# Start-up and first projection reordered: mean, first hi part, KV weight split, weight and score schedules

A Trainium2 kernel in raw Bass, reviewed for correctness before it was run.

## The reference

~~~python
import numpy as np
import jax
import jax.numpy as jnp
def _softmax(x, axis=-1):
    return jax.nn.softmax(x, axis=axis)
def _gelu(x):
    return jax.nn.gelu(x, approximate=True)
def _silu(x):
    return jax.nn.silu(x)
def _sigmoid(x):
    return jax.nn.sigmoid(x)
def _layernorm(x, axis=-1, eps=1e-05):
    m = jnp.mean(x, axis=axis, keepdims=True)
    v = jnp.var(x, axis=axis, keepdims=True)
    return (x - m) / jnp.sqrt(v + eps)
def _scatter_add(tgt, idx, src, axis=0):
    return tgt.at[idx].add(src)
def _segment_sum(src, seg, n):
    return jax.ops.segment_sum(src, seg, n)
kernel_name = 'mk_seq_preln_d1_jaxref_r4_3ef11b'
def setup_inputs(seed: int=0):
    np.random.seed(seed)
    _w = jnp.asarray
    def _L0_attn_setup():
        import jax, jax.numpy as jnp
        import numpy as np
        HIDDEN = 1024
        NUM_HEADS = 32
        HEAD_DIM = HIDDEN // NUM_HEADS
        B, S = (2, 256)
        def _alibi_slopes(n):
            start = 2.0 ** (-2.0 ** (-(np.log2(n) - 3)))
            return np.array([start ** (i + 1) for i in range(n)], dtype=np.float32)
        key = jax.random.key(seed)
        k1, k2, k3, k4 = jax.random.split(key, 4)
        hidden_states = jax.random.normal(k1, (B, S, HIDDEN), jnp.float32)
        Wq = jax.random.normal(k2, (HIDDEN, HIDDEN), jnp.float32) * 0.02
        Wkv = jax.random.normal(k3, (HIDDEN, 2 * HEAD_DIM), jnp.float32) * 0.02
        Wo = jax.random.normal(k4, (HIDDEN, HIDDEN), jnp.float32) * 0.02
        return {'hidden_states': hidden_states, 'Wq': Wq, 'Wkv': Wkv, 'Wo': Wo}
    _L0_attn_in = _L0_attn_setup()
    def _L0_ffn_setup():
        import jax, jax.numpy as jnp
        import numpy as np
        IN_FEATURES = 1024
        def _dequantize(qweight, scale, zero_point):
            N, K_packed = qweight.shape
            groups = K_packed // 3
            p = qweight.reshape(N, groups, 3)
            v0 = p[:, :, 0] & 63
            v1 = p[:, :, 0] >> 6 & 63
            v2 = p[:, :, 1] & 63
            v3 = p[:, :, 2] & 63
            unpacked = jnp.stack([v0, v1, v2, v3], axis=2).reshape(N, groups * 4)
            unpacked = unpacked[:, :IN_FEATURES]
            return (unpacked.astype(jnp.float32) - zero_point) * scale
        key = jax.random.key(seed)
        k1, k2, k3, k4, k5 = jax.random.split(key, 5)
        x = jax.random.normal(k1, (8, 512, 1024), dtype=jnp.float32)
        qweight = jax.random.randint(k2, (1024, 768), 0, 1024, dtype=jnp.int32)
        weight_scale = jax.random.uniform(k3, (1024, 1), dtype=jnp.float32) * 0.02 + 0.001
        weight_zero_point = jax.random.uniform(k4, (1024, 1), dtype=jnp.float32) * 63.0
        bias = jax.random.normal(k5, (1024,), dtype=jnp.float32)
        return {'x': x, 'qweight': qweight, 'weight_scale': weight_scale, 'weight_zero_point': weight_zero_point, 'bias': bias}
    _L0_ffn_in = _L0_ffn_setup()
    _d = {'L0_attn_hidden_states': _L0_attn_in['hidden_states'], 'L0_attn_Wq': _L0_attn_in['Wq'], 'L0_attn_Wkv': _L0_attn_in['Wkv'], 'L0_attn_Wo': _L0_attn_in['Wo'], 'L0_ffn_qweight': _L0_ffn_in['qweight'], 'L0_ffn_weight_scale': _L0_ffn_in['weight_scale'], 'L0_ffn_weight_zero_point': _L0_ffn_in['weight_zero_point'], 'L0_ffn_bias': _L0_ffn_in['bias']}
    _x0 = _d['L0_attn_hidden_states']
    _d['L0_attn_hidden_states'] = jax.random.normal(jax.random.fold_in(jax.random.key(seed), 1), (4, 512, 1024), dtype=_x0.dtype)
    del _x0
    return _d
def reference(L0_attn_hidden_states, L0_attn_Wq, L0_attn_Wkv, L0_attn_Wo, L0_ffn_qweight, L0_ffn_weight_scale, L0_ffn_weight_zero_point, L0_ffn_bias):
    def _L0_attn_ref(hidden_states, Wq, Wkv, Wo):
        import jax, jax.numpy as jnp
        import numpy as np
        HIDDEN = 1024
        NUM_HEADS = 32
        HEAD_DIM = HIDDEN // NUM_HEADS
        B, S = (2, 256)
        def _alibi_slopes(n):
            start = 2.0 ** (-2.0 ** (-(np.log2(n) - 3)))
            return np.array([start ** (i + 1) for i in range(n)], dtype=np.float32)
        b, s, h = hidden_states.shape
        scale = HEAD_DIM ** (-0.5)
        q = (hidden_states @ Wq).reshape(b, s, NUM_HEADS, HEAD_DIM)
        kv = hidden_states @ Wkv
        k, v = (kv[..., :HEAD_DIM], kv[..., HEAD_DIM:])
        scores = jnp.einsum('bqhd,bkd->bhqk', q, k) * scale
        pos = jnp.arange(s)
        slopes = jnp.asarray(_alibi_slopes(NUM_HEADS))
        bias = slopes[:, None, None] * (pos[None, None, :] - pos[None, :, None]).astype(jnp.float32)
        causal = pos[None, :] <= pos[:, None]
        scores = jnp.where(causal[None, None], scores + bias[None], -jnp.inf)
        attn = jax.nn.softmax(scores, axis=-1)
        out = jnp.einsum('bhqk,bkd->bqhd', attn, v).reshape(b, s, h)
        return out @ Wo
    def _L0_ffn_ref(x, qweight, weight_scale, weight_zero_point, bias):
        import jax, jax.numpy as jnp
        import numpy as np
        IN_FEATURES = 1024
        def _dequantize(qweight, scale, zero_point):
            N, K_packed = qweight.shape
            groups = K_packed // 3
            p = qweight.reshape(N, groups, 3)
            v0 = p[:, :, 0] & 63
            v1 = p[:, :, 0] >> 6 & 63
            v2 = p[:, :, 1] & 63
            v3 = p[:, :, 2] & 63
            unpacked = jnp.stack([v0, v1, v2, v3], axis=2).reshape(N, groups * 4)
            unpacked = unpacked[:, :IN_FEATURES]
            return (unpacked.astype(jnp.float32) - zero_point) * scale
        w = _dequantize(qweight, weight_scale, weight_zero_point)
        return jnp.einsum('bsk,nk->bsn', x, w) + bias
    x = L0_attn_hidden_states
    x = x + _L0_attn_ref(_layernorm(x, axis=-1), L0_attn_Wq, L0_attn_Wkv, L0_attn_Wo)
    x = x + _L0_ffn_ref(_layernorm(x, axis=-1), L0_ffn_qweight, L0_ffn_weight_scale, L0_ffn_weight_zero_point, L0_ffn_bias)
    return x
_drawn_inputs = setup_inputs
def setup_inputs(seed=0):
    import zlib
    import numpy as np
    out = dict(_drawn_inputs(seed))
    spreads = {}
    factors = {}
    for name, (base, spread) in spreads.items():
        noise = np.random.default_rng([zlib.crc32(name.encode()), seed]).standard_normal(out[name].shape)
        drawn = base * np.exp(spread * noise) if base else spread * noise
        out[name] = jnp.asarray(drawn.astype(out[name].dtype))
    for name, factor in factors.items():
        out[name] = (out[name] * factor).astype(out[name].dtype)
    return out
~~~

## The kernel before

This version passed the check below.

Parts that the change does not touch are left out, as marked.

~~~python
from contextlib import ExitStack
import concourse.bass as bass
import numpy as np
from concourse import mybir
ALU = mybir.AluOpType
ACT = mybir.ActivationFunctionType
F32 = mybir.dt.float32
F32R = mybir.dt.float32r
BF16 = mybir.dt.bfloat16
I32 = mybir.dt.int32
P = 128
B, S, D = 4, 512, 1024
HEADS, HD = 32, 32
ROWS = B * S
CK = D // P
TPB = S // P
TILES = ROWS // P
GROUPS = HEADS // 4
EPS = 1e-5
LOWEST = -3.0e38
ABOVE = 40.0
SCALE = float(HD) ** -0.5
R_BIAS, R_MAX, R_END = 96, 98, 100
KB_LEN = tuple(S - P * kb for kb in range(4))
PT_COLS = sum(KB_LEN)
ADD_AT = 0
PT_AT = (384, 896, 1280, 1536)
PT_ROW = 1664
UNITS = tuple((kb, j, 1) for kb in (0, 1) for j in range(4)) + ((2, 0, 2), (2, 2, 2), (3, 0, 4))
NU = len(UNITS)
TURN_AT = 2
RING = NU + 1
UNITS_TO = (4, 8, 10, 11)
STEPS = GROUPS * B
HEADS_ALL = 4 * STEPS
AHEAD = 8
HALVES = 2 * CK
# ... lines 38 to 41 left out
def layer(nc, x, x_t, wq, wkv, wo, qweight_t, rows, kpos, slopes, out_t, qh_d, ql_d, ext_d, wi_d, inv_d, o_d, st_d):
    ctx = ExitStack()
    with ctx:
        def sem(name):
            return ctx.enter_context(nc.semaphore(name))
        def tensors(stack, side="left"):
            def sb(name, shape, dt=F32):
                return stack.enter_context(nc.sbuf_tensor(name, shape, dt, side=side))
# ... lines 50 to 118 left out
        p_s = ctx.enter_context(nc.psum_tensor("p_s", [P, 3, S], F32))
        p_st = ctx.enter_context(nc.psum_tensor("p_st", [P, 3, S], F32))
        p_o2 = ctx.enter_context(nc.psum_tensor("p_o2", [P, 2, S], F32))
# ... lines 122 to 166 left out
        acc_done, pr_hi, pr_lo, summed = (sem(n) for n in ("acc_done", "pr_hi", "pr_lo", "summed"))
        centred, y_hi, y_lo, squared, sq_added = (sem(n) for n in ("centred", "y_hi", "y_lo", "squared", "sq_added"))
        ys_raw, dev_done, rstd_done, ysn_done = (sem(n) for n in ("ys_raw", "dev_done", "rstd_done", "ysn_done"))
        offset_done, pre_done, res_done = sem("offset_done"), sem("pre_done"), sem("res_done")
        stored = [[sem(f"stored{i}{h}") for h in range(2)] for i in range(2)]
        LASTB = B - 1
        BY_ACT = (6, 7, 4, 5) + tuple(range(2 * TPB, TILES))
        IN_ORDER = tuple(range(TPB)) + BY_ACT
        APART = {6: qi[:, :].bitcast(F32), 7: qw[:, :].bitcast(F32)}
        CENTRE = {4: (0, 1), 5: (2, 3), 6: (4, 5), 7: (6, 7)}
        TURN_M = (2, 3, 3)
        UNPACK = {2: 0, 6: 1}
        EARLY = {3: 0, 4: 8, 5: 16, 6: 24}
        x_rows = x.rearrange("b s d -> (b s) d")
        xt_v = x_t.rearrange("(c p) n -> p c n", p=P)
        wq_v = wq.rearrange("(c p) n -> p c n", p=P)
        qw_v = qweight_t.rearrange("(a p j) n -> a j p n", a=2, j=3)
        st_v = st_d.rearrange("b (i p) -> b i p", p=P)
        wi_v = wi_d.rearrange("m p e n -> p m e n")
        pair = (qt[:, 0, :], qt[:, 1, :], mean_b[:, :], rstd_b[:, 1, :])
        LATER = {3: (8, 9), 4: (10, 11), 6: (12, 13)}
        WQ_ORDER = [u for c in range(CK) for u in (c,) + LATER.get(c, ())] + [14, 15]
        wo_v = wo.rearrange("(c p) n -> p c n", p=P)
        PHASES = (("o", 0), ("o", 1), ("f", 0), ("o", 2), ("f", 1), ("o", 3), ("f", 2), ("f", 3))
        MEAN, YSUM, SQUARES = range(3)
        SPILL_AT = (0, P, 3 * P, 6 * P)
        BANK, BANK_AT = (0, 0, 1, 2), (0, P, 0, 0)
        BANK_LAST = (1, 1, 2, 3)
        def xt(b, low):
            return (xt0 if b % 2 == 0 else xt1)[:, CK * low:CK * low + CK, :]
        def x_tile(T):
            return APART[T] if T in APART else xin[:, T % 3, :]
        def x_landed(T):
            if T in APART:
                return x_apart[T % 2], 16
            return x_in[T % 3], 16 * sum(i % 3 == T % 3 and i not in APART for i in range(T + 1))
        def bank(n):
            return n % 5 if n <= CK * LASTB else (n - CK * LASTB - 1) % 2
# ... lines 205 to 219 left out
        def tile_at(kind, t, m):
            return CK * PHASES.index((kind, t)) + m
        def o_part(k, low):
            return (o_b if k // CK == 1 else o_a)[:, k % CK, low, :]
        def y_part(t, m, low):
            return o_a[:, m, low, :] if t == B - 1 else (yl if low else yh)[:, m, :]
        def x2_part(t, m):
# ... lines 227 to 249 left out
        def _(sp):
# ... lines 251 to 254 left out
            def load_x(T):
                before = max((i for i in range(T) if i % 3 == T % 3 and i not in APART), default=-1)
                if T not in APART and before in BY_ACT:
                    sp.wait_ge(sq_done, BY_ACT.index(before) + 1)
                elif T not in APART:
                    at_least(sp, ln_stats, 2 * before + 2)
                sp.dma_start(x_tile(T), x_rows[T * P:(T + 1) * P, :]).then_inc(x_landed(T)[0], 16)
            def load_xs(b, c):
                at_least(sp, x_lo, CK * (b - 1) + c + 1)
                sp.dma_start(xs[:, c, :], xt_v[:, c, b * S:(b + 1) * S]).then_inc(xs_in[c], 16)
            def store_stats(b):
                sp.wait_ge(st_taken, b + 1)
                sp.dma_start(st_v[b], turned_st[:, :]).then_inc(st_out, 16)
            def spread_stats(b):
                sp.wait_ge(st_out, 16 * (b + 1))
                if b > 0:
                    sp.wait_ge(mean_done, 1)
                    at_least(sp, x_mid, CK * b if b > 1 else 0)
                    sp.dma_start(mean_b[:, :], st_d[b:b + 1, 0:S].to_broadcast([P, S])).then_inc(mean_in, 16)
                at_least(sp, q_freed, CK * (b - 1))
                at_least(sp, kt_done, 4 * (b - 1))
                sp.dma_start(rstd_b[:, b % 2, :], st_d[b:b + 1, S:2 * S].to_broadcast([P, S])).then_inc(rstd_in, 16)
            def load_codes(e):
                if e % 4 != 1:
                    at_least(sp, unpacked, e)
                    sp.wait_ge(sq_done, BY_ACT.index(7) + 1)
                    sp.dma_start(qw[:, :], qw_v[e // 4, max(e % 4 - 1, 0)]).then_inc(qw_in, 16)
            def project(b):
# ... lines 283 to 407 left out
                sp.dma_start(inv_at(k), src).then_inc(inv_landed(k)[0], 16)
            def load_wi(m):
                if m < CK - 1:
                    sp.wait_ge(wi_freed, m + 1)
                else:
                    sp.wait_ge(tile_done, tile_at("o", 1, CK - 1) + 1)
                sp.dma_start(wi[:, m, :, :].bitcast(F32), wi_d[m]).then_inc(wi_in[m], 16)
            def store(t, m):
                sp.wait_ge(res_done, CK * t + m + 1)
                sp.dma_start(out_t[m * P:(m + 1) * P, t * S:(t + 1) * S], x2_part(t, m)).then_inc(stored[t % 2][m // 4], 16)
            for c in range(CK):
                load_xs(0, c)
            for u in range(CK):
                load_wq(u)
            for T in range(3):
                load_x(T)
            for u in range(CK, 2 * CK):
                load_wq(u)
            for T in (6, 7, 3, 4, 5):
                load_x(T)
            for c in range(5):
                load_xs(1, c)
            store_stats(0)
            load_xs(1, 5)
            spread_stats(0)
# ... lines 433 to 494 left out
        def _(pool):
# ... lines 496 to 500 left out
            def add(s, part):
# ... lines 502 to 506 left out
                else:
# ... lines 508 to 510 left out
                    pool.tensor_tensor(to, to, p[:, :, PT_AT[2]:PT_AT[2] + 2 * P], ALU.add).then_inc(add_done, 1)
            def o_normal(k):
                pool.wait_ge(o_in[k % 4], 16 * (k // 4) + 16)
                pool.wait_ge(*inv_landed(k))
                pool.tensor_tensor(ob[:, k % 4, :], ob[:, k % 4, :], inv_at(k), ALU.mult).then_inc(o_norm, 1)
            def o_low(k):
                pool.wait_ge(o_hi, k + 1)
                pool.tensor_tensor(o_part(k, 1), ob[:, k % 4, :], o_part(k, 0), ALU.subtract).then_inc(o_lo, 1)
            def add_x2(t, m):
                pool.wait_ge(evicted, tile_at("o", t, m) + 1)
# ... lines 521 to 537 left out
            def y_low(m):
                k = CK * LASTB + m
                pool.wait_ge(y_hi, k + 1)
                pool.tensor_tensor(y_part(LASTB, m, 1), xc_at(LASTB, m), y_part(LASTB, m, 0), ALU.subtract).then_inc(y_lo, 1)
            def add_offset(t, m):
                pool.wait_ge(offset_done, m + 1)
                pool.tensor_tensor(x2_part(t, m), x2_part(t, m), xc[:, m % 3, :], ALU.add).then_inc(pre_done, 1)
            pool.memset(ident[:, :], 0.0).then_inc(consts, 1)
            pool.memset(share[:, :], 1.0 / D).then_inc(consts, 1)
            pool.memset(pick[:, :], 1.0).then_inc(consts, 1)
            pool.memset(mask[:, :], ABOVE).then_inc(consts, 1)
            pool.memset(eps[:, :], EPS).then_inc(consts, 1)
            pool.wait_ge(consts, 5)
            pool.affine_select(out=ident[:, :], in_=ident[:, :], compare_op=ALU.not_equal, fill=1.0, base=0,
                               pattern=[[-1, P]], channel_multiplier=1).then_inc(consts, 1)
            own = mask[:, S - P:S]
            pool.affine_select(out=own, in_=own, compare_op=ALU.is_ge, fill=LOWEST, base=0,
                               pattern=[[-1, P]], channel_multiplier=1).then_inc(consts, 1)
            for at in (0, 8):
                pool.memset(pick[:, at:at + 7], 0.0).then_inc(consts, 1)
            pool.memset(mr[:, 0, 0:TPB], 0.0).then_inc(consts, 1)
            for m in mx:
                pool.memset(m[:, :], 0.0).then_inc(mx_clear, 1)
            for s in range(STEPS):
                cut(s, 0)
                cut(s, 1)
                add(s, 0)
                cut(s, 2)
                cut(s, 3)
                add(s, 1)
            for m in range(1, CK):
                add_x2(0, m)
            for t in (1, 2, 3):
                for m in range(CK):
                    if m > 0:
                        add_x2(t, m)
# ... lines 574 to 576 left out
                    if t == 1 and m > 4:
                        o_normal(2 * CK + m - 5)
                        o_low(2 * CK + m - 5)
                    if t == 2 and m > 3:
# ... lines 581 to 594 left out
                    add_square(LASTB, m // 2)
            for m in range(4, CK):
                add_square(LASTB, m)
            for m in range(CK):
                add_offset(LASTB, m)
        @block.tensor
        def _(pe):
            def mean():
                pe.wait_ge(consts, 9)
                pe.wait_ge(mx_clear, 2)
                for _ in range(10):
                    pe.matmul(p_mean[:, 0:P], share[:, :], mx[0][:, :], start=True, stop=True)
                for i in range(4):
                    pe.wait_ge(pair_done, i + 1)
                    last = pe.matmul(p_mean, share[:, :], pair[i], start=(i == 0), stop=(i == 3))
                last.then_inc(mean_done, 1)
            def turn_stats(b):
                pe.wait_ge(ln_rstd, TPB * (b + 1))
                at_least(pe, neg_mean, TPB * b)
                if b == 0:
                    pe.wait_ge(consts, 10)
                    pe.wait_ge(x_mid, CK)
                else:
                    pe.wait_ge(st_taken, b)
                pe.transpose(p_mean[0:2 * TPB, 0:P], mr[:, b % 2, :], ident[:, :]).then_inc(st_turned, 1)
            def keys_values(b, c, low):
                if not low:
                    if c == 0:
                        pe.wait_ge(kv_lo, 1)
                        at_least(pe, kv_sum, b)
                    pe.wait_ge(x_hi, CK * b + c + 1)
                    pe.matmul(p_kv, wkv2[:, c, :], xt(b, 0)[:, c, :], start=(c == 0), stop=False, skip_group_check=True)
                else:
                    pe.wait_ge(x_lo, CK * b + c + 1)
                    last = pe.matmul(p_kv[0:64, :], wkv2[:, c, 0:64], xt(b, 1)[:, c, :], start=False, stop=(c == CK - 1),
                                     skip_group_check=True)
                    if c == CK - 1:
                        last.then_inc(kv_done, 1)
            def queries(b, m, c, low):
                n, cols = CK * b + m, slice(m * P, (m + 1) * P)
                dst, wh, wl = p_q[bank(n)], wqh[:, c, cols], wql[:, c, cols]
                if not low:
                    if c == 0:
                        at_least(pe, q_freed, bank_before(n) + 1)
                    if b == 0:
                        pe.wait_ge(wq_lo, WQ_ORDER.index(CK * (m // 4) + c) + 1)
                    pe.matmul(dst, wh, xt(b, 0)[:, c, :], start=(c == 0), stop=False)
                    pe.matmul(dst, wl, xt(b, 0)[:, c, :], start=False, stop=False)
                else:
                    last = pe.matmul(dst, wh, xt(b, 1)[:, c, :], start=False, stop=(c == CK - 1))
                    if c == CK - 1:
                        last.then_inc(q_done, 1)
            def turn_v(b):
                pe.wait_ge(kt_done, 4 * b + 4)
                at_least(pe, vst_done, b)
                for i in range(TPB):
                    last = pe.transpose(p_vt[:, i, :], kt[:, i * P:(i + 1) * P], ident[:, :])
                last.then_inc(vt_done, 1)
            def project(b):
                together = 4 if b == 0 else 2
                for c in range(CK):
                    for low in (False, True):
                        keys_values(b, c, low)
                        for m in range(together):
                            queries(b, m, c, low)
                    if b == 0 and c == 5:
                        turn_stats(0)
                for m in range(together, CK):
                    for c in range(CK):
                        for low in (False, True):
                            queries(b, m, c, low)
                        if b == LASTB and m in EARLY:
                            score(EARLY[m] + c)
                        if b == LASTB and (m, c) == (6, 0):
                            turn_max(0)
                        if b == LASTB and (m, c) == (7, 2):
                            turn_max(1)
                        if b == 0 and (m, c) == (5, 3):
                            turn_stats(1)
                    if m == (7 if b == 0 else 4):
                        turn_v(b)
                    if 0 < b < LASTB and m == TURN_M[b]:
                        turn_stats(b + 1)
            def score(n):
                s, j, qb = n // 16, n // 4 % 4, n % 4
                b = s // GROUPS
                if n == 0:
                    pe.wait_ge(mx_clear, 2)
                    pe.wait_ge(q_freed, CK * LASTB + 1)
                    pe.wait_ge(kst_ext, B)
                    pe.wait_ge(k_done, 2)
                if n % 16 == 0:
                    pe.wait_ge(q_in[s % 4], 64 * (s // 4) + 64)
                if qb != 1:
                    at_least(pe, max_done, n - qb - 4 + BANK_LAST[qb] + 1)
                keys = (qb + 1) * P
                pe.matmul(scores_of(n), qst[s % 4][0:R_MAX, j, qb * P:(qb + 1) * P],
                          kst[0:R_MAX, b * S:b * S + keys], start=True, stop=True).then_inc(s_done, 1)
            def free_bank(s, at):
                before = RING * s + at - 3
# ... lines 695 to 706 left out
            def score_t(s, k):
# ... lines 708 to 716 left out
                pe.matmul(p_st[:, place(k) % 3, 0:heads * KB_LEN[kb]], kst[0:R_END, b * S + kb * P:b * S + (kb + 1) * P],
                          qst[s % 4][0:R_END, j:j + heads, kb * P:S], start=True, stop=True).then_inc(st_done, 1)
            def values(s, kb):
                b = s // GROUPS
# ... lines 721 to 729 left out
                if kb == 3:
                    last.then_inc(v_done, 1)
            def totals(s, part):
                b, g = s // GROUPS, s % GROUPS
# ... lines 734 to 741 left out
                if part == 1:
                    last.then_inc(pv_done, 1)
            VALUES_AT = {1: (0,), 4: (1,), 6: (2, 3)}
            TOTALS_AT = {9: (0, 1)}
            FIRST_AT = {(STEPS - 2, 6): 0, (STEPS - 2, 10): 1, (STEPS - 1, 3): 2, (STEPS - 1, 6): 3, (STEPS - 1, 9): 4}
# ... lines 747 to 771 left out
            def out_part(t, m, c):
# ... lines 773 to 782 left out
                if c == CK - 1:
                    last.then_inc(tile_done, 1)
                elif (t, m) == (1, CK - 1):
                    last.then_inc(wi_freed, 1)
            def first_tiles(c):
                for m in range(3):
# ... lines 789 to 792 left out
            def ffn_tile(t, m):
# ... lines 794 to 797 left out
                for c in range(CK):
# ... lines 799 to 801 left out
                    last = pe.matmul(ring[u % 5], wi[:, m, c, :], y_part(t, c, 1), start=False, stop=(c == CK - 1))
                last.then_inc(tile_done, 1)
            def over_features(t, i):
                if i == MEAN:
# ... lines 806 to 816 left out
                pe.matmul(dst, share_r[:, :], pr[:, 0, :], start=True, stop=False)
                pe.matmul(dst, share_r[:, :], pr[:, 1, :], start=False, stop=True).then_inc(summed, 1)
            mean()
            for b in range(B):
# ... lines 821 to 859 left out
        def _(act):
            def std(T):
                act.wait_ge(ln_aggr, T + 1)
                act.activation(mv[:, T, 2:3], mv[:, T, 1:2], ACT.Sqrt, bias=eps[:, 0:1]).then_inc(ln_std, 1)
# ... lines 864 to 876 left out
            def take_stats(b):
                act.wait_ge(st_turned, b + 1)
                at_least(act, st_out, 16 * b)
                act.copy(turned_st[:, :], p_mean[0:2 * TPB, 0:P]).then_inc(st_taken, 1)
            def x_high(b, c):
                act.wait_ge(x_mid, CK * b + c + 1)
                if c == 0:
                    at_least(act, q_done, CK * (b - 1))
                act.copy(xt(b, 0)[:, c, :], xs[:, c, :]).then_inc(x_hi, 1)
            def wq_high(u):
                half, c = u // CK, u % CK
                act.wait_ge(raw_in[c], 16 * half + 16)
                act.copy(wqh[:, c, half * S:(half + 1) * S], raw[:, u, :]).then_inc(wq_hi, 1)
            def low_weights(b):
                act.wait_ge(kv_done, b + 1)
                at_least(act, kt_done, 4 * b)
                act.copy(kv[:, :], p_kv[64:P, :]).then_inc(kv_low, 1)
            def project(b):
# ... lines 895 to 898 left out
                for m in range(CK):
# ... lines 900 to 911 left out
                    at_least(act, q_out[m % 2], 32 * (4 * b + m // 2))
                    act.copy(qh[:, m % 2, :], qt[:, m % 2, :]).then_inc(qh_done, 1)
                    if m == (2 if b == 0 else 0):
                        low_weights(b)
# ... lines 916 to 1018 left out
                    y_high(t, m + 1)
                    if m == 2:
                        pair_high(t, YSUM)
                    square(t, m)
                    square(t, m + 1)
                pair_high(t, SQUARES)
                deviation(t)
            def offset(t, m):
                act.wait_ge(ysn_done, t + 1)
                act.wait_ge(sq_added, 7 * t + 7)
                at_least(act, pre_done, CK * t + m - 2)
                act.activation(xc[:, m % 3, :], ysn[:, :], ACT.Copy, scale=zs[:, m:m + 1]).then_inc(offset_done, 1)
            act.dma_start(raw_kv[:, :, :], wkv.rearrange("p (c n) -> p c n", c=CK)).then_inc(kv_in, 16)
            act.dma_start(kt[R_BIAS:R_END, :], kpos).then_inc(kpos_in, 16)
            act.wait_ge(kv_in, 16)
            act.copy(wkv2[:, :, 0:64], raw_kv[:, :, :]).then_inc(kv_hi, 1)
            act.wait_ge(consts, 5)
            for c in range(CK):
                x_high(0, c)
                wq_high(c)
                if c in (1, 2, 3, 5):
                    std((1, 2, 3, 5).index(c))
                if c == 5:
                    statistics(6)
                if c == 6:
                    take_stats(0)
                for u in LATER.get(c, ()):
                    wq_high(u)
            statistics(7)
            wq_high(14)
            wq_high(15)
            statistics(4)
            statistics(5)
            for b in range(B):
# ... lines 1053 to 1059 left out
            act.wait_ge(max_done, 4 * HEADS_ALL)
            act.copy(share_r[:, :], share[:, :]).then_inc(share_done, 1)
            pair_high(0, MEAN)
            chain(0)
# ... lines 1064 to 1078 left out
        def _(dve):
            def moments(T):
                t, par = T % TPB, T // TPB % 2
                dve.wait_ge(*x_landed(T))
# ... lines 1083 to 1085 left out
                dve.bn_aggr(mv[:, T, 0:2], stats[:, T % 2, :, :].rearrange("p a b -> p (a b)")).then_inc(ln_aggr, 1)
            def rstd(T):
                t, par, n = T % TPB, T // TPB % 2, IN_ORDER.index(T)
                at_least(dve, st_turned, T // TPB - 1)
                dve.wait_ge(ln_std, n + 1)
                dve.reciprocal(mr[:, par, TPB + t:TPB + t + 1], mv[:, n % 4, 2:3]).then_inc(ln_rstd, 1)
            def centre(b, c):
                dve.wait_ge(xs_in[c], 16 * (b + 1))
                if b == 0:
                    dve.wait_ge(mean_done, 1)
                else:
                    dve.wait_ge(mean_in, 16 * b)
                dve.tensor_tensor(xs[:, c, :], xs[:, c, :], p_mean if b == 0 else mean_b[:, :],
                                  ALU.subtract if b == 0 else ALU.add).then_inc(x_mid, 1)
            def x_low(b, c):
                dve.wait_ge(x_hi, CK * b + c + 1)
                dve.tensor_tensor(xt(b, 1)[:, c, :], xs[:, c, :], xt(b, 0)[:, c, :], ALU.subtract).then_inc(x_lo, 1)
            def wq_low(u):
                half, c = u // CK, u % CK
                dve.wait_ge(wq_hi, WQ_ORDER.index(u) + 1)
                at = (slice(None), c, slice(half * S, (half + 1) * S))
                dve.tensor_tensor(wql[at], raw[:, u, :], wqh[at], ALU.subtract).then_inc(wq_lo, 1)
            def unpack(e):
                dve.wait_ge(qw_in, 16 * qw_loads(e))
                at_least(dve, wt_done, e)
                dve.wait_ge(sq_done, BY_ACT.index(6) + 1)
                if e % 4 == 1:
                    dve.tensor_scalar(qi[:, :], qw[:, :], 6, 63, ALU.logical_shift_right, ALU.bitwise_and).then_inc(unpacked, 1)
                else:
                    dve.tensor_scalar(qi[:, :], qw[:, :], 63, None, ALU.bitwise_and).then_inc(unpacked, 1)
            def keys_values(b):
                cols = slice(b * S, (b + 1) * S)
                dve.wait_ge(kv_low, b + 1)
# ... lines 1119 to 1124 left out
                for r in (0, 32, 64):
                    dve.scalar_tensor_tensor(out=kt[r:r + 32, :], in0=kv[0:32, :], scalar=SCALE, in1=rstd_b[0:32, b % 2, :],
                                             op0=ALU.mult, op1=ALU.mult).then_inc(kt_done, 1)
                dve.tensor_tensor(kt[96:P, :], kv[32:64, :], rstd_b[32:64, b % 2, :], ALU.mult).then_inc(kt_done, 1)
                dve.wait_ge(kt_done, 4 * b + 3)
                dve.tensor_copy(kst[0:96, cols], kt[0:96, :]).then_inc(k_done, 1)
                dve.wait_ge(k_done, 2 * b + 1)
                dve.tensor_tensor(kst[64:96, cols], kt[64:96, :], kst[64:96, cols], ALU.subtract).then_inc(k_done, 1)
            def scaled_q(n):
                b, m = n // CK, n % CK
                dve.wait_ge(q_done, n + 1)
                dve.wait_ge(rstd_in, 16 * (b + 1))
                at_least(dve, ql_done, n - 1)
                dve.tensor_tensor(qt[:, m % 2, :], p_q[bank(n)], rstd_b[:, b % 2, :], ALU.mult).then_inc(q_freed, 1)
            def q_low(n):
                b, m = n // CK, n % CK
                dve.wait_ge(qh_done, n + 1)
                at_least(dve, q_out[m % 2], 32 * (n // 2))
                dve.tensor_tensor(ql[:, m % 2, :], qt[:, m % 2, :], qh[:, m % 2, :], ALU.subtract).then_inc(ql_done, 1)
            def project(b):
                more = b < LASTB
                for m in range(CK):
                    n = CK * b + m
                    if m in UNPACK:
                        unpack(2 * b + UNPACK[m])
                    if not more and m == 7:
                        max_low(1)
                    if not more and m in EARLY:
                        for i in range(CK):
                            maximum(EARLY[m] + i)
                            if m == 6 and i == 2:
                                max_low(0)
                    if more and m == CK - 1:
                        for c in CENTRE[m]:
                            centre(b + 1, c)
                            x_low(b + 1, c - 1)
                        x_low(b + 1, CK - 1)
                    scaled_q(n)
                    if n < CK * B - 1:
                        q_low(n)
                    if b == 0 and m == 1:
                        rstd(4)
                        rstd(5)
                    if 0 < b < LASTB and m in (0, 1):
                        for t in (2 * m, 2 * m + 1):
                            rstd(4 * b + 4 + t)
                    if m == (3 if b == 0 else 1):
                        keys_values(b)
                    if more and m < CK - 1:
                        for c in CENTRE.get(m, ()):
                            centre(b + 1, c)
                            if c > 0:
                                x_low(b + 1, c - 1)
            def maximum(n):
                s, j, qb = n // 16, n // 4 % 4, n % 4
                if n == 0:
# ... lines 1181 to 1187 left out
                dve.tensor_tensor_reduce(spill[:, SPILL_AT[qb]:SPILL_AT[qb] + keys], scores_of(n),
                                         mask[:, S - keys:S], 1.0, LOWEST, ALU.add, ALU.max,
                                         mx[s % 2][:, n % 16:n % 16 + 1]).then_inc(max_done, 1)
            def max_low(s):
                dve.wait_ge(mh_done, s + 1)
                at_least(dve, m_in[s % 2], 32 * (s // 2))
                dve.scalar_tensor_tensor(out=ml[:, s % 2, :], in0=turned_max(s)[0:16, :], scalar=-1.0, in1=mh[:, s % 2, :],
                                         op0=ALU.mult, op1=ALU.subtract).then_inc(ml_done, 1)
            def invert(b, part):
                dve.wait_ge(sums_taken, 2 * b + 2)
                of = slice(part * 32, part * 32 + 32)
                dve.reciprocal(sums[:, of], sums[:, of]).then_inc(inv_done, 1)
            def wo_low(h):
                dve.wait_ge(wo_hi, h + 1)
                dve.tensor_tensor(wo_half(wol, h), wo_half(ob, h), wo_half(woh, h), ALU.subtract).then_inc(wo_lo, 1)
            def attend(s):
                first = 4 * (4 * s + AHEAD)
                for i in range(16):
                    if first + i < 4 * HEADS_ALL:
                        maximum(first + i)
                    if s == 0 and i == 3:
                        q_low(CK * B - 1)
                    if s == STEPS - 2 and i == 0:
                        o_normal(5)
                        o_normal(6)
                    if i == 3 and 0 < s < STEPS - 1:
                        max_low(s + 1)
                    if i % 4 == 1 and s > GROUPS and s % GROUPS in (2, 3, 4, 5):
                        invert(s // GROUPS - 1, 4 * (s % GROUPS - 2) + i // 4)
                    if i == 9 and 0 <= s - 3 < HALVES:
                        wo_low(s - 3)
                    if i == 9 and s in (20, 22, 24, 26, 28):
                        o_normal((s - 20) // 2)
                    if i == 9 and s in (21, 23, 25, 27, 29):
                        o_low((s - 21) // 2)
                    if s == STEPS - 2 and i == 4:
                        o_low(5)
                        o_low(6)
                        o_normal(7)
                    if s == STEPS - 1 and i == 0:
                        o_low(7)
                        for k in range(CK, CK + 6):
                            o_normal(k)
            def o_normal(k):
                dve.wait_ge(o_in[k % 4], 16 * (k // 4) + 16)
                dve.wait_ge(*inv_landed(k))
                dve.tensor_tensor(o_normal_at(k), ob[:, k % 4, :], inv_at(k), ALU.mult).then_inc(o_norm, 1)
            def o_low(k):
                dve.wait_ge(o_hi, k + 1)
                dve.tensor_tensor(o_part(k, 1), o_normal_at(k), o_part(k, 0), ALU.subtract).then_inc(o_lo, 1)
            def evict_o(t, m):
                u = tile_at("o", t, m)
# ... lines 1240 to 1242 left out
            def pair_low(t, i):
                dve.wait_ge(pr_hi, 3 * t + i + 1)
                dve.tensor_tensor(pr[:, 1, :], squares_of(t) if i == SQUARES else acc[:, :], pr[:, 0, :],
                                  ALU.subtract).then_inc(pr_lo, 1)
            def centre2(t, m):
                k = CK * t + m
# ... lines 1249 to 1260 left out
                if 0 < t and m < 3:
                    dve.wait_ge(res_done, CK * min(t, 2))
                dve.tensor_tensor(xc_at(t, m), x2_part(t, m), p_mean2, ALU.subtract).then_inc(centred, 1)
            def y_low(t, m):
                k = CK * t + m
                dve.wait_ge(y_hi, k + 1)
                dve.tensor_tensor(y_part(t, m, 1), xc_at(t, m), y_part(t, m, 0), ALU.subtract).then_inc(y_lo, 1)
            def sum_centred(t):
                dve.scalar_tensor_tensor(out=acc[:, :], in0=p_mean2, scalar=-float(CK), in1=acc[:, :],
# ... lines 1270 to 1296 left out
                dve.wait_ge(rstd_done, 2 * t + 2)
                at_least(dve, res_done, k - 1)
                if t == 2 and m < 2:
                    dve.wait_ge(o_lo, CK * B)
                dve.wait_ge(tile_done, u + 1)
                dve.scalar_tensor_tensor(out=scaled_at(t, m), in0=ring[u % 5], scalar=scal[:, m:m + 1], in1=dev[:, :],
                                         op0=ALU.mult, op1=ALU.mult).then_inc(evicted, 1)
            def result(t, m):
                dve.wait_ge(pre_done, CK * t + m + 1)
                dve.wait_ge(evicted, tile_at("f", t, m) + 1)
                dve.scalar_tensor_tensor(out=x2_part(t, m), in0=scaled_at(t, m), scalar=scal[:, 2 * CK + m:2 * CK + m + 1],
                                         in1=x2_part(t, m), op0=ALU.add, op1=ALU.add).then_inc(res_done, 1)
            dve.wait_ge(kv_in, 16)
            dve.wait_ge(kv_hi, 1)
            dve.tensor_tensor(wkv2[:, :, 64:P], raw_kv[:, :, :], wkv2[:, :, 0:64], ALU.subtract).then_inc(kv_lo, 1)
            for i in range(4):
                for c in (2 * i, 2 * i + 1):
                    dve.wait_ge(xs_in[c], 16)
                dve.tensor_tensor(pair[i], xs[:, 2 * i, :], xs[:, 2 * i + 1, :], ALU.add).then_inc(pair_done, 1)
            centre(0, 0)
            for c in range(CK):
                if c + 1 < CK:
                    centre(0, c + 1)
                x_low(0, c)
                wq_low(c)
                if c in (1, 2, 3, 5):
                    rstd((1, 2, 3, 5).index(c))
                if c in (0, 1, 2, 4):
                    moments((0, 1, 2, 4).index(c))
                for u in LATER.get(c, ()):
                    wq_low(u)
            rstd(6)
            dve.wait_ge(kpos_in, 16)
            for i in range(B):
                dve.tensor_copy(kst[R_BIAS:R_END, i * S:(i + 1) * S], kt[R_BIAS:R_END, :]).then_inc(kst_ext, 1)
            rstd(7)
            wq_low(14)
            wq_low(15)
            for b in range(B):
                project(b)
            for s in range(STEPS):
                attend(s)
            for m in range(3):
                evict_o(0, m)
            o_normal(CK + 6)
            o_normal(CK + 7)
            for m in range(3, CK):
# ... lines 1344 to 1385 left out
def build(nc, x, x_t, wq, wkv, wo, qweight_t, rows, kpos, slopes, out_t):
    qh_d = nc.dram_tensor("qh_d", [D, ROWS], F32, kind="Internal").ap()
    ql_d = nc.dram_tensor("ql_d", [D, ROWS], F32, kind="Internal").ap()
    ext_d = nc.dram_tensor("ext_d", [2, HEADS * S], F32, kind="Internal").ap()
    wi_d = nc.dram_tensor("wi_d", [CK, P, CK, P], F32, kind="Internal").ap()
    inv_d = nc.dram_tensor("inv_d", [B, P, S], F32, kind="Internal").ap()
    o_d = nc.dram_tensor("o_d", [D, ROWS], F32, kind="Internal").ap()
    st_d = nc.dram_tensor("st_d", [B, 2 * S], F32, kind="Internal").ap()
# ... lines 1394 to 1405 left out
def kernel(L0_attn_hidden_states, L0_attn_Wq, L0_attn_Wkv, L0_attn_Wo, L0_ffn_qweight, L0_ffn_weight_scale,
# ... lines 1407 to 1421 left out
    for name, value in given.items():
        a = np.ascontiguousarray(value)
        arrays[f"in_{name}_dram"] = a
        args.append(nc.dram_tensor(f"in_{name}_dram", a.shape, mybir.dt.from_np(a.dtype), kind="ExternalInput").ap())
    out_t = nc.dram_tensor("out_dram", (D, ROWS), F32, kind="ExternalOutput").ap()
# ... lines 1427 to 1430 left out
~~~

## The change

The change shortens the start of the kernel and smooths the last projection. The feature mean takes chunks 6 and 7 of `xs` straight into the PE, and DVE writes the first high part of x itself. The KV low weights move to Pool, and the KV weight load moves to the SP queue. Query matmuls are split into three passes, so the high-weight pass can start before the low weights and the KV weights are ready. Early scores, statistics turns and some DVE operations are re-placed so that no engine waits long.

~~~diff
--- before.py
+++ after.py
@@ -175,17 +175,18 @@
         APART = {6: qi[:, :].bitcast(F32), 7: qw[:, :].bitcast(F32)}
         CENTRE = {4: (0, 1), 5: (2, 3), 6: (4, 5), 7: (6, 7)}
         TURN_M = (2, 3, 3)
         UNPACK = {2: 0, 6: 1}
-        EARLY = {3: 0, 4: 8, 5: 16, 6: 24}
+        EARLY = {3: (4, 0, 4), 4: (0, 4, 8), 5: (0, 12, 8), 6: (0, 20, 8), 7: (0, 28, 4)}
+        TURN_IN = ((5, 3), (4, 0), (4, 0))
         x_rows = x.rearrange("b s d -> (b s) d")
         xt_v = x_t.rearrange("(c p) n -> p c n", p=P)
         wq_v = wq.rearrange("(c p) n -> p c n", p=P)
         qw_v = qweight_t.rearrange("(a p j) n -> a j p n", a=2, j=3)
         st_v = st_d.rearrange("b (i p) -> b i p", p=P)
         wi_v = wi_d.rearrange("m p e n -> p m e n")
-        pair = (qt[:, 0, :], qt[:, 1, :], mean_b[:, :], rstd_b[:, 1, :])
-        LATER = {3: (8, 9), 4: (10, 11), 6: (12, 13)}
+        pair = (qt[:, 0, :], qt[:, 1, :], mean_b[:, :])
+        LATER = {4: (8,), 5: (9, 10), 6: (11, 12), 7: (13,)}
         WQ_ORDER = [u for c in range(CK) for u in (c,) + LATER.get(c, ())] + [14, 15]
         wo_v = wo.rearrange("(c p) n -> p c n", p=P)
         PHASES = (("o", 0), ("o", 1), ("f", 0), ("o", 2), ("f", 1), ("o", 3), ("f", 2), ("f", 3))
         MEAN, YSUM, SQUARES = range(3)
@@ -416,8 +417,9 @@
                 sp.wait_ge(res_done, CK * t + m + 1)
                 sp.dma_start(out_t[m * P:(m + 1) * P, t * S:(t + 1) * S], x2_part(t, m)).then_inc(stored[t % 2][m // 4], 16)
             for c in range(CK):
                 load_xs(0, c)
+            sp.dma_start(raw_kv[:, :, :], wkv.rearrange("p (c n) -> p c n", c=CK)).then_inc(kv_in, 16)
             for u in range(CK):
                 load_wq(u)
             for T in range(3):
                 load_x(T)
@@ -557,8 +559,11 @@
                 pool.memset(pick[:, at:at + 7], 0.0).then_inc(consts, 1)
             pool.memset(mr[:, 0, 0:TPB], 0.0).then_inc(consts, 1)
             for m in mx:
                 pool.memset(m[:, :], 0.0).then_inc(mx_clear, 1)
+            pool.wait_ge(kv_in, 16)
+            pool.wait_ge(kv_hi, 1)
+            pool.tensor_tensor(wkv2[:, :, 64:P], raw_kv[:, :, :], wkv2[:, :, 0:64], ALU.subtract).then_inc(kv_lo, 1)
             for s in range(STEPS):
                 cut(s, 0)
                 cut(s, 1)
                 add(s, 0)
@@ -603,11 +608,14 @@
                 pe.wait_ge(consts, 9)
                 pe.wait_ge(mx_clear, 2)
                 for _ in range(10):
                     pe.matmul(p_mean[:, 0:P], share[:, :], mx[0][:, :], start=True, stop=True)
-                for i in range(4):
+                for i in range(3):
                     pe.wait_ge(pair_done, i + 1)
-                    last = pe.matmul(p_mean, share[:, :], pair[i], start=(i == 0), stop=(i == 3))
+                    pe.matmul(p_mean, share[:, :], pair[i], start=(i == 0), stop=False)
+                for c in (6, 7):
+                    pe.wait_ge(xs_in[c], 16)
+                    last = pe.matmul(p_mean, share[:, :], xs[:, c, :], start=False, stop=(c == 7))
                 last.then_inc(mean_done, 1)
             def turn_stats(b):
                 pe.wait_ge(ln_rstd, TPB * (b + 1))
                 at_least(pe, neg_mean, TPB * b)
@@ -629,18 +637,17 @@
                     last = pe.matmul(p_kv[0:64, :], wkv2[:, c, 0:64], xt(b, 1)[:, c, :], start=False, stop=(c == CK - 1),
                                      skip_group_check=True)
                     if c == CK - 1:
                         last.then_inc(kv_done, 1)
-            def queries(b, m, c, low):
+            def queries(b, m, c, what):
                 n, cols = CK * b + m, slice(m * P, (m + 1) * P)
                 dst, wh, wl = p_q[bank(n)], wqh[:, c, cols], wql[:, c, cols]
-                if not low:
-                    if c == 0:
+                if what < 2:
+                    if c == 0 and what == 0:
                         at_least(pe, q_freed, bank_before(n) + 1)
                     if b == 0:
-                        pe.wait_ge(wq_lo, WQ_ORDER.index(CK * (m // 4) + c) + 1)
-                    pe.matmul(dst, wh, xt(b, 0)[:, c, :], start=(c == 0), stop=False)
-                    pe.matmul(dst, wl, xt(b, 0)[:, c, :], start=False, stop=False)
+                        pe.wait_ge((wq_hi, wq_lo)[what], WQ_ORDER.index(CK * (m // 4) + c) + 1)
+                    pe.matmul(dst, (wh, wl)[what], xt(b, 0)[:, c, :], start=(c == 0 and what == 0), stop=False)
                 else:
                     last = pe.matmul(dst, wh, xt(b, 1)[:, c, :], start=False, stop=(c == CK - 1))
                     if c == CK - 1:
                         last.then_inc(q_done, 1)
@@ -652,30 +659,34 @@
                 last.then_inc(vt_done, 1)
             def project(b):
                 together = 4 if b == 0 else 2
                 for c in range(CK):
-                    for low in (False, True):
-                        keys_values(b, c, low)
+                    if (b, c) != (0, 0):
+                        keys_values(b, c, False)
+                    for what in range(2):
                         for m in range(together):
-                            queries(b, m, c, low)
+                            queries(b, m, c, what)
+                        if (b, c, what) == (0, 0, 0):
+                            keys_values(b, c, False)
+                    keys_values(b, c, True)
+                    for m in range(together):
+                        queries(b, m, c, 2)
                     if b == 0 and c == 5:
                         turn_stats(0)
                 for m in range(together, CK):
                     for c in range(CK):
-                        for low in (False, True):
-                            queries(b, m, c, low)
-                        if b == LASTB and m in EARLY:
-                            score(EARLY[m] + c)
+                        for what in range(3):
+                            queries(b, m, c, what)
+                        if b == LASTB and m in EARLY and 0 <= c - EARLY[m][0] < EARLY[m][2]:
+                            score(EARLY[m][1] + c - EARLY[m][0])
                         if b == LASTB and (m, c) == (6, 0):
                             turn_max(0)
-                        if b == LASTB and (m, c) == (7, 2):
+                        if b == LASTB and (m, c) == (7, 5):
                             turn_max(1)
-                        if b == 0 and (m, c) == (5, 3):
-                            turn_stats(1)
+                        if b < LASTB and (m, c) == TURN_IN[b]:
+                            turn_stats(b + 1)
                     if m == (7 if b == 0 else 4):
                         turn_v(b)
-                    if 0 < b < LASTB and m == TURN_M[b]:
-                        turn_stats(b + 1)
             def score(n):
                 s, j, qb = n // 16, n // 4 % 4, n % 4
                 b = s // GROUPS
                 if n == 0:
@@ -1027,18 +1038,18 @@
                 act.wait_ge(ysn_done, t + 1)
                 act.wait_ge(sq_added, 7 * t + 7)
                 at_least(act, pre_done, CK * t + m - 2)
                 act.activation(xc[:, m % 3, :], ysn[:, :], ACT.Copy, scale=zs[:, m:m + 1]).then_inc(offset_done, 1)
-            act.dma_start(raw_kv[:, :, :], wkv.rearrange("p (c n) -> p c n", c=CK)).then_inc(kv_in, 16)
             act.dma_start(kt[R_BIAS:R_END, :], kpos).then_inc(kpos_in, 16)
             act.wait_ge(kv_in, 16)
             act.copy(wkv2[:, :, 0:64], raw_kv[:, :, :]).then_inc(kv_hi, 1)
             act.wait_ge(consts, 5)
             for c in range(CK):
-                x_high(0, c)
+                if c > 0:
+                    x_high(0, c)
                 wq_high(c)
-                if c in (1, 2, 3, 5):
-                    std((1, 2, 3, 5).index(c))
+                if c in (2, 3, 4, 5):
+                    std(c - 2)
                 if c == 5:
                     statistics(6)
                 if c == 6:
                     take_stats(0)
@@ -1146,15 +1157,15 @@
                 for m in range(CK):
                     n = CK * b + m
                     if m in UNPACK:
                         unpack(2 * b + UNPACK[m])
+                    if not more and m in EARLY:
+                        for i in range(EARLY[m][2]):
+                            maximum(EARLY[m][1] + i)
+                            if m == 6 and i == 2:
+                                max_low(0)
                     if not more and m == 7:
                         max_low(1)
-                    if not more and m in EARLY:
-                        for i in range(CK):
-                            maximum(EARLY[m] + i)
-                            if m == 6 and i == 2:
-                                max_low(0)
                     if more and m == CK - 1:
                         for c in CENTRE[m]:
                             centre(b + 1, c)
                             x_low(b + 1, c - 1)
@@ -1208,9 +1219,8 @@
                     if s == 0 and i == 3:
                         q_low(CK * B - 1)
                     if s == STEPS - 2 and i == 0:
                         o_normal(5)
-                        o_normal(6)
                     if i == 3 and 0 < s < STEPS - 1:
                         max_low(s + 1)
                     if i % 4 == 1 and s > GROUPS and s % GROUPS in (2, 3, 4, 5):
                         invert(s // GROUPS - 1, 4 * (s % GROUPS - 2) + i // 4)
@@ -1220,8 +1230,9 @@
                         o_normal((s - 20) // 2)
                     if i == 9 and s in (21, 23, 25, 27, 29):
                         o_low((s - 21) // 2)
                     if s == STEPS - 2 and i == 4:
+                        o_normal(6)
                         o_low(5)
                         o_low(6)
                         o_normal(7)
                     if s == STEPS - 1 and i == 0:
@@ -1305,25 +1316,24 @@
                 dve.wait_ge(pre_done, CK * t + m + 1)
                 dve.wait_ge(evicted, tile_at("f", t, m) + 1)
                 dve.scalar_tensor_tensor(out=x2_part(t, m), in0=scaled_at(t, m), scalar=scal[:, 2 * CK + m:2 * CK + m + 1],
                                          in1=x2_part(t, m), op0=ALU.add, op1=ALU.add).then_inc(res_done, 1)
-            dve.wait_ge(kv_in, 16)
-            dve.wait_ge(kv_hi, 1)
-            dve.tensor_tensor(wkv2[:, :, 64:P], raw_kv[:, :, :], wkv2[:, :, 0:64], ALU.subtract).then_inc(kv_lo, 1)
-            for i in range(4):
+            for i in range(3):
                 for c in (2 * i, 2 * i + 1):
                     dve.wait_ge(xs_in[c], 16)
                 dve.tensor_tensor(pair[i], xs[:, 2 * i, :], xs[:, 2 * i + 1, :], ALU.add).then_inc(pair_done, 1)
+            dve.wait_ge(mean_done, 1)
+            dve.tensor_tensor(xt(0, 0)[:, 0, :], xs[:, 0, :], p_mean, ALU.subtract).then_inc(x_hi, 1)
             centre(0, 0)
             for c in range(CK):
+                wq_low(c)
+                x_low(0, c)
                 if c + 1 < CK:
                     centre(0, c + 1)
-                x_low(0, c)
-                wq_low(c)
-                if c in (1, 2, 3, 5):
-                    rstd((1, 2, 3, 5).index(c))
-                if c in (0, 1, 2, 4):
-                    moments((0, 1, 2, 4).index(c))
+                if c in (2, 3, 4, 5):
+                    rstd(c - 2)
+                if c in (1, 2, 3, 4):
+                    moments(c - 1)
                 for u in LATER.get(c, ()):
                     wq_low(u)
             rstd(6)
             dve.wait_ge(kpos_in, 16)
~~~

## The check

The check is the build for the chip, then a run in the instruction-level simulator with its race detector on. The run must end, and the outputs must be finite and agree with the reference within bounds. The ways it can end:

A. it passes
B. a data race: two accesses to the same memory (SBUF, PSUM or DRAM) that nothing orders, a PSUM bank conflict among them
C. a semaphore race: a wait that different increments can meet, or an increment or clear that is not ordered with a wait and can change what the wait sees
D. deadlock or hang: instructions wait on each other for ever, whether the build finds the cycle, the simulator stops, or the run times out
E. NaN or inf turns up in an output or on the way
F. wrong values: finite, but they differ from the reference by more than the check allows
G. a read of memory that was never written or still holds another tile's data, or an access out of bounds
H. the build refuses the kernel: no space, an operand or instruction that the hardware rules do not allow, or a check of the builder such as low-precision accumulation
I. the chip stops the program with an error

## The review, before the run

**Least trusted place: the first query matmuls on PE, b = 0 and c = 0.**
- Before, `project` called `keys_values(b, c, False)` ahead of the queries of each chunk. That function holds the only shown PE wait on the high part: `pe.wait_ge(x_hi, CK * b + c + 1)`. The queries that followed read `xt(b, 0)[:, c, :]` under its cover.
- Now `if (b, c) != (0, 0): keys_values(b, c, False)` skips it for the first chunk. The call comes only after the `what == 0` pass. So `queries(0, m, 0, 0)` for m = 0..3 runs first and reads `xt(0, 0)[:, 0, :]`.
- Its own waits are `at_least(pe, q_freed, bank_before(n) + 1)`, which should be empty for the first use of a bank, and `wq_hi >= 1`.

**Does `wq_hi >= 1` order that read after the write?**
- The writer is now DVE: `dve.tensor_tensor(xt(0, 0)[:, 0, :], xs[:, 0, :], p_mean, ALU.subtract).then_inc(x_hi, 1)`.
- `wq_hi` comes from ACT `wq_high(0)`. ACT skips `x_high(0, 0)` because of `if c > 0`. Before `wq_high(0)` it has waited only on `kv_in`, `consts` and `raw_in[0]`. None of these depends on DVE's write.
- PE's own past ends in `mean_done`, which is what releases DVE. The DVE write and the four PE reads are therefore concurrent.
- In time they are close. After the last `xs` chunk lands, DVE needs one fp32 matmul and one 512-column PSUM operation. `wq_hi` needs two more loads and ACT copies. If PE wins, it reads bytes never written. If DVE wins, the pair is still unordered.

**The two-engine `x_hi` count is sound.** DVE makes increment 1. ACT's first is `x_high(0, 1)`, which needs `x_mid >= 2`. `centre(0, 1)` follows `x_low(0, 0)`, which waited for `x_hi >= 1`.

**Same-engine reuse on DVE.** `centre(0, 0)` overwrites `xs[:, 0, :]` right after the new operation reads it, with no semaphore between. This is write-after-read on an in-order engine, a smaller doubt. `p_mean` is safe, since `turn_stats(0)` waits for `x_mid` 8.

**Mean.** `pair_done` reaches 3 and PE waits for 1, 2 and 3. Chunks 6 and 7 wait on `xs_in`. Start is on the first matmul and stop on the last. `centre` waits for `mean_done` before overwriting `xs`. Safe.

**KV weights.** Pool waits for `kv_in` and `kv_hi`, and PE waits for `kv_lo`. Safe in the shown code.

**Weight order.** `WQ_ORDER` becomes 0,1,2,3,4,8,5,9,10,6,11,12,7,13,14,15. ACT and DVE both issue in that order. `wh` waits on `wq_hi` and `wl` on `wq_lo`. Safe.

**Statistics.** `moments` runs at c = 1..4 and `std`/`rstd` at c = 2..5. Each `std(c - 2)` needs a `moments` issued one trip earlier. `turn_stats(0)` needs `ln_rstd` 4, reached at c = 5, and `x_mid` 8, reached at c = 6 ahead of anything behind `take_stats(0)`. No cycle.

**Scores.** The counts 4 + 8 + 8 + 8 + 4 cover 0..31 once on PE and DVE. `score(20)` needs `max_done >= 18`, and maxima through 19 are issued before m = 6. Turn 1 at (7, 5) follows `score(31)` at (7, 3). DVE issues `maximum(31)` before `max_low(1)`.

**`TURN_IN`.** At (4, 0) PE depends additionally only on bank releases from the previous batch. No cycle.

**`o_normal(6)` after `max_low(31)`.** ACT's order there is not shown, which leaves a small chance of a circular wait.

**Numerics.** Rounding `xs - p_mean` directly should give the same high part as centring and then copying. Finite error is unlikely apart from the race.

Chances: A 4%, B 84%, C 1%, D 3%, E 3%, F 1%, G 3%, H 1%, I 0%.

Forecast: B.

## The result

The version read memory that it had not written, or went out of bounds.

~~~text
RuntimeError: Attempt to read data for sbuf tensor xt0 (id: 20) accessed memory that's uninitialized
~~~

## The repair

A later version passed the same check. Against the failing version:

~~~diff
--- before.py
+++ after.py
@@ -656,18 +656,20 @@
                 at_least(pe, vst_done, b)
                 for i in range(TPB):
                     last = pe.transpose(p_vt[:, i, :], kt[:, i * P:(i + 1) * P], ident[:, :])
                 last.then_inc(vt_done, 1)
             def project(b):
                 together = 4 if b == 0 else 2
                 for c in range(CK):
                     if (b, c) != (0, 0):
                         keys_values(b, c, False)
+                    else:
+                        pe.wait_ge(x_hi, 1)
                     for what in range(2):
                         for m in range(together):
                             queries(b, m, c, what)
                         if (b, c, what) == (0, 0, 0):
                             keys_values(b, c, False)
                     keys_values(b, c, True)
                     for m in range(together):
                         queries(b, m, c, 2)
                     if b == 0 and c == 5:
@@ -1103,18 +1105,20 @@
             def centre(b, c):
                 dve.wait_ge(xs_in[c], 16 * (b + 1))
                 if b == 0:
                     dve.wait_ge(mean_done, 1)
                 else:
                     dve.wait_ge(mean_in, 16 * b)
                 dve.tensor_tensor(xs[:, c, :], xs[:, c, :], p_mean if b == 0 else mean_b[:, :],
                                   ALU.subtract if b == 0 else ALU.add).then_inc(x_mid, 1)
             def x_low(b, c):
+                if (b, c) == (0, 0):
+                    dve.wait_ge(x_mid, 1)
                 dve.wait_ge(x_hi, CK * b + c + 1)
                 dve.tensor_tensor(xt(b, 1)[:, c, :], xs[:, c, :], xt(b, 0)[:, c, :], ALU.subtract).then_inc(x_lo, 1)
             def wq_low(u):
                 half, c = u // CK, u % CK
                 dve.wait_ge(wq_hi, WQ_ORDER.index(u) + 1)
                 at = (slice(None), c, slice(half * S, (half + 1) * S))
                 dve.tensor_tensor(wql[at], raw[:, u, :], wqh[at], ALU.subtract).then_inc(wq_lo, 1)
             def unpack(e):
                 dve.wait_ge(qw_in, 16 * qw_loads(e))
~~~

## Which parts matter

Each of these was run through the same check:

- only the part of the repair at lines 665 to 665 (from `for what in range(2):`) of the failing version: failed with a data race ("RaceCondition: Single-core race (core 0) / READ(xs) without proper synchronization with prior op WRITE(xs) which is DVE instruction #5, but this READ is only synchronized with DVE instructions through #4. / Prior Instruction I-8658 : DVE TensorTensor wait:S[mean_done]>=1 out=[dt.float32@xs_set:[[4096, 128], [1, 512]]] in=[dt.float32@xs_set:[[4096, 128], [1, 512]], dt.float32@p_st_set+1024:[[1536, 128], [1, 512]]] op=AluOpType.subtract  update:S[x_mid]++1")
- only the part of the repair at lines 1112 to 1112 (from `dve.wait_ge(x_hi, CK * b + c + 1)`) of the failing version: read memory that it had not written, or went out of bounds, as before

## Why

**Two orderings were lost when the first high part moved to DVE and the first `keys_values` call moved behind the `what == 0` pass.** The reported one is between PE and DVE.

**The reported fault.** In the version before, `project` called `keys_values(b, c, low)` first in every chunk. Its high branch holds `pe.wait_ge(x_hi, CK * b + c + 1)`, and PE runs in order, so that wait also covered the queries behind it. The change skips the call for the first chunk, `if (b, c) != (0, 0):`, and makes it only after the `what == 0` pass.

For b = 0, c = 0 the order is therefore:

1. PE finishes `mean()`; its last matmul raises `mean_done`.
2. DVE waits for `mean_done`, then writes `xt(0, 0)[:, 0, :]` and raises `x_hi` to 1.
3. PE goes on without waiting for step 2. `queries(0, m, 0, 0)`, m = 0..3, shows only the bank guard and `wq_hi >= 1`.

`wq_hi >= 1` comes from ACT's `wq_high(0)`. The waits shown ahead of it on ACT are `kv_in`, `consts` and `raw_in[0]`. None depends on DVE's write. PE can therefore read chunk 0 of `xt0` while it holds nothing, which is what the message says of `xt0`.

**The hidden fault.** `x_low(0, 0)` reads `xs[:, 0, :]`, which `centre(0, 0)` has just written on the same engine. Before, its wait for `x_hi >= 1` was enough: ACT's `x_high(0, 0)` first waited for `x_mid >= 1`. Now DVE raises `x_hi` one operation before `centre(0, 0)`. Counting DVE's work gives three pair adds (#1 to #3), the high-part write (#4) and `centre(0, 0)` (#5). The race text agrees: the read is synchronized "through #4" and the prior write is "DVE instruction #5".

**The repair.** Both parts are needed:

- `pe.wait_ge(x_hi, 1)` in the new `else` puts every query of the first chunk behind DVE's write. With this part alone the uninitialised read is gone and the race on `xs` appears, so the PE read was the source of the first message.
- `dve.wait_ge(x_mid, 1)` for `(b, c) == (0, 0)` orders `x_low(0, 0)` after `centre(0, 0)`. With this part alone the uninitialised read stays, as before.

**They cure the faults.** The first `x_hi` increment can only be DVE's. ACT's first is `x_high(0, 1)`, which needs `x_mid >= 2`; `centre(0, 1)` follows `x_low(0, 0)`, which itself waits for `x_hi >= 1`. No cycle arises: PE has already raised `mean_done`, and `centre(0, 0)` stands ahead of `x_low(0, 0)` on DVE. Later chunks of batch 0 keep the old chain, because their `x_hi` still comes from ACT after `x_mid`.

**Not involved.** The mean taken from `xs` chunks 6 and 7, the KV low weights on Pool, `LATER`, `EARLY`, `TURN_IN` and the moved `o_normal(6)` stay as they were in the version that passed.

**Not settled.** The message names no reading instruction. By how much PE was ahead is not shown.

## On a chip

The PE read can do harm: engines are ordered only by semaphores, so a PE that gets ahead multiplies whatever chunk 0 of `xt0` held before, and each of the first four query tiles whose pass reads it early comes out wrong, with no error shown to stop it; this rests on the code and on the Trainium skill's architecture overview. The race on `xs` may be harmless there, because `wq_low(0)` stands between `centre(0, 0)` and `x_low(0, 0)` and the skill's VectorE page measured one intervening DVE operation as enough to remove such a stale read.

## The review in hindsight

The review found the cause and chose another letter. It named the skipped `keys_values` call, the four PE reads and the missing order. It also wrote "If PE wins, it reads bytes never written", which is what happened, yet it gave G 3% and B 84%.

The step behind that was "In time they are close", followed by reasons why `wq_hi` would come late. PE's lead was left at that, with no close look. PE passes from its last mean matmul straight to the queries, while DVE must first see `mean_done` and then run a 512-column operation. If `wq_hi` is up by then, PE is ahead. Nothing shown writes that chunk earlier, so the early read stops the run as uninitialised.

The review also missed the second fault. Under "Same-engine reuse on DVE" it weighed `centre(0, 0)` overwriting what the new operation had read and the reuse of `p_mean`, not `x_low(0, 0)` reading what `centre(0, 0)` writes. It had `x_low(0, 0)` and its `x_hi >= 1` wait in hand when it called the count sound. It did not ask what that wait used to imply. The old `x_high` line `act.wait_ge(x_mid, CK * b + c + 1)` shows that `x_hi` once stood for `x_mid` as well, and the new producer raises it before `centre(0, 0)`.

## What to carry to other kernels

When a call that contains a wait is moved or skipped, list every later instruction on that engine that relied on the wait, and check that a wait for the same write still stands ahead of each. When the producer of a semaphore changes, check what the old producer had itself waited for, because consumers may have depended on that chain; this holds for a consumer on the same engine too. An unordered first read of a buffer can surface as an uninitialised read and hide a second race behind it.
